# A change to a kernel

A Trainium2 kernel in raw Bass. Each change is traced through the code before it is run; then its result is given, and at the end why.

## The inputs

From the reference program:

~~~python
kernel_name = 'mk_gnn_preln_d2_gnn_r8_3ab9ff'
~~~

The reference program's inputs, by name, type and shape:

~~~text
x: float32 [12500, 64]
src: int32 [400000]
dst: int32 [400000]
edge_attr_64: float32 [400000, 64]
edge_weight: float32 [400000]
L0_gnn_W: float32 [64, 64]
L0_gnn_b: float32 [64]
L1_gnn_global_attr: float32 [512, 64]
L1_gnn_W1: float32 [192, 64]
L1_gnn_b1: float32 [64]
L1_gnn_W2: float32 [64, 64]
L1_gnn_b2: float32 [64]
L1_gnn_W3: float32 [64, 64]
L1_gnn_b3: float32 [64]
L1_gnn_g1: float32 [64]
L1_gnn_bt1: float32 [64]
L1_gnn_g2: float32 [64]
L1_gnn_bt2: float32 [64]
L1_gnn_g3: float32 [64]
L1_gnn_bt3: float32 [64]
~~~

## The kernel

This version passes the check below. Parts that the changes do not touch are left out, as marked.

~~~python
import concourse.bass as bass
from concourse import mybir
from contextlib import ExitStack
N = 12500
E = 400000
D = 64
P = 128
B = -(-N // P)
LAST = N - (B - 1) * P
NPAD = B * P
W = D + 1
T = 25
TT = E // P
CS = TT // T
ST = 5
KS = T // ST
KB = ST * B
UB = 5
HU = 7
HV = 16
HT = 15
# ... lines 22 to 24 left out
HR = HU * HT
HC = HV * HT
# ... lines 27 to 29 left out
TA = 18
NT = (E - EG) // P
NB = NT // TA
SPAN = 7
KEY = SPAN * B
KH = KEY // 2
RA = TA * SPAN
BI = 5
NI = CS // UB - 2
TB = BI * TA
# ... lines 40 to 66 left out
def gnn_kernel(nc, x, src, dst, ea, ew, w0, b0, gattr, w1, b1, w2, b2, w3, b3, g1, bt1, g2, bt2, g3, bt3, out):
    f32, bf16, f16, i32 = mybir.dt.float32, mybir.dt.bfloat16, mybir.dt.float16, mybir.dt.int32
    ALU, ACT, AX = mybir.AluOpType, mybir.ActivationFunctionType, mybir.AxisListType
# ... lines 70 to 85 left out
    with ctx:
        def sb(name, shape, dt=f32):
            return ctx.enter_context(nc.sbuf_tensor(name, shape, dt))
        def sem(name):
            return ctx.enter_context(nc.semaphore(name))
        VT = sb("VT", [P, (B + 1) * P])
        AT = sb("AT", [P, (B + 1) * P])
        Hs = sb("Hs", [P, B * D])
        S1 = sb("S1", [P, HP // 2 + 1 + UB * T * W])
# ... lines 95 to 101 left out
        EB = HP // 2 + 1
# ... lines 103 to 113 left out
        cmask = AT[0:HR, 12230:12230 + HC]
# ... lines 115 to 132 left out
        sel_u = sb("sel_u", [HR, HU])
        row_u = sb("row_u", [P, 2])
# ... lines 135 to 137 left out
        pick = sb("pick", [HU, HU, 2])
        nrow = sb("nrow", [1, B])
        src_c = sb("src_c", [P, UB, T], i32)
        sidx = sb("sidx", [P, UB, T], i32)
# ... lines 142 to 151 left out
        iota_i = sb("iota_i", [P, P], i32)
        iota_f = sb("iota_f", [P, P])
        iota_b = sb("iota_b", [P, P], bf16)
        mod_i = sb("mod_i", [P, P], i32)
        pid_i = sb("pid_i", [P, 1], i32)
        pid_f = sb("pid_f", [P, 1])
        pmod_i = sb("pmod_i", [P, 1], i32)
        pmod_f = sb("pmod_f", [P, 1])
        ident = sb("ident", [P, P])
        fold = sb("fold", [P, P])
        before = sb("before", [P, P])
        before_h = sb("before_h", [P, P], f16)
        last_row = sb("last_row", [P, P])
        ones = sb("ones", [P, P])
# ... lines 166 to 175 left out
        tmm_i = sb("tmm_i", [NB, 2, TA], i32)
        tmm_f = sb("tmm_f", [NB, 2, TA])
# ... lines 178 to 188 left out
        arow_i = sb("arow_i", [TB, 3, P], i32)
        ahl_i = sb("ahl_i", [TB, 2, P], i32)
        arow = sb("arow", [TB, 5, P])
        aw_b = sb("aw_b", [TB, P], bf16)
        abase_i = sb("abase_i", [TB, 1], i32)
        abase = sb("abase", [TB, 1])
        abatch = sb("abatch", [TB, BI])
        batch_of = sb("batch_of", [TB, BI])
        acol = sb("acol", [P, 2 * TB])
        pj_i = sb("pj_i", [P, 1], i32)
        pj_f = sb("pj_f", [P, 2])
# ... lines 200 to 203 left out
        rown = sb("rown", [P, BI])
        roh = sb("roh", [P, P])
        MT_sb = sb("MT_sb", [P, RA])
        M_sb = sb("M_sb", [P, D])
        tile_of = sb("tile_of", [TB, RA])
        slot_of = sb("slot_of", [P, 1])
# ... lines 210 to 213 left out
        tio_i = S1[0:TB, EB + 1800:EB + 1800 + RA].bitcast(i32)
        slot_i = S1[:, EB + 2000:EB + 2000 + RA].bitcast(i32)
        slot_f = S1[:, EB + 2200:EB + 2200 + RA]
        slot_m = S1[:, EB + 2400:EB + 2400 + RA]
        mod_f = S1[:, EB + 2600:EB + 2600 + P]
        rt_i = S1[:, EB + 2800:EB + 2800 + 2 * HR].rearrange("p (k n) -> p k n", k=2).bitcast(i32)
        rt_f = S1[:, EB + 3050:EB + 3050 + 2 * HR].rearrange("p (k n) -> p k n", k=2)
        ct_i = S1[:, EB + 3300:EB + 3300 + HC].bitcast(i32)
        cmul = VT[0:HR, DB + 1000:DB + 1000 + HC]
# ... lines 223 to 243 left out
        MT_ps = [PS[n * D:(n + 1) * D, 5 * 512:5 * 512 + RA] for n in range(2)]
        MT_all = bank(5, RA)
        small_ps = PS[:, 3 * 512 + 448:3 * 512 + 464]
        M_ps = PS[0:RA, 3 * 512 + 128:3 * 512 + 192]
        aT_ps = bank(6, 5 * TB).rearrange("p (n t) -> p n t", t=TB)
        ab_ps = PS[0:RA, 6 * 512 + 5 * TB:6 * 512 + 5 * TB + BI]
        aw_ps = bank(3, P, D)
        iota_ps = bank(4, P)
        cnt_ps = bank(5, HC, HR)
        cntT_ps = bank(6, HU, HV * ST)
        ex_ps = bank(7, HV * ST, HU)
        tot_ps = PS[0:HU, 7 * 512 + 100:7 * 512 + 101]
        rb_ps = PS[0:HU, 7 * 512 + 102:7 * 512 + 103]
        row_ps = bank(4, (B + 1) * ST, 2)
# ... lines 258 to 272 left out
        s_src = sem("src_loaded")
# ... lines 274 to 277 left out
        s_const = sem("constants_ready")
# ... lines 279 to 297 left out
        s_bp2 = sem("pair_tables_product")
        s_pt = sem("pair_tables_ready")
        s_O = sem("bucket_one_hots_ready")
        s_L = sem("chunk_starts_product")
        s_R = sem("chunk_ends_ready")
# ... lines 303 to 308 stand in the diff
        s_sc = [sem(f"edge_rows_scattered_{q}") for q in range(UB)]
        s_ip = sem("iota_in_psum")
        s_mw = sem("chunk_weighted")
        s_xc = sem("centred")
        s_sq = sem("squared")
# ... lines 314 to 319 left out
        s_Hs = sem("h_table_rows_in_sbuf")
# ... lines 321 to 331 left out
        s_ap = sem("tile_weights_product")
        s_ke = sem("tile_weights_in_sbuf")
# ... lines 334 to 342 left out
        s_wp = sem("chunk_product")
        s_wa = sem("chunk_added")
# ... lines 345 to 348 left out
        s_pa = sem("pair_added")
# ... lines 350 to 359 left out
        s_fok = sem("extra_buffers_free")
# ... lines 361 to 363 left out
        s_fm = sem("extra_product")
# ... lines 365 to 384 left out
        cuts = [2 + (2 * UB - 2) * i // NG for i in range(NG + 1)]
        block = ctx.enter_context(nc.Block())
        @block.sync
        def _(sp):
# ... lines 389 to 396 left out
            def load_batches(g, b, nb):
                sp.wait_ge(s_ak, g)
                for n in range(3):
                    a = tile_v[n][ds(b * TA, nb * TA), :]
                    sp.dma_start(arow_i[0:nb * TA, n, :], a.bitcast(i32) if n == 2 else a).then_inc(s_al, 16)
            def load_chunk(c, q):
                for to, a in zip((gsrc_i, gdst_i, gew), chunk_of):
                    sp.dma_start(to[:, q, 0:TG], a[ds(c * P, P), :]).then_inc(s_gm[q], 16)
            def refill(c, q, rounds):
                sp.wait_ge(s_sc[q], 16 * T * rounds)
                load_rows(c, q)
            sp.dma_start(src_i, src_v).then_inc(s_src, 16)
            sp.wait_ge(s_zero, 1)
            sp.dma_start(units_v[E // UT:NU * P, :], zrow).then_inc(s_da, 16)
            load_x(X1)
            for n, w in enumerate((w0, w1[0:D, :], w1[D:2 * D, :], w2, w3)):
                for o in (0, D):
                    sp.dma_start(Wd[o:o + D, n, o:o + D], w).then_inc(s_w, 16)
            sp.dma_start(Wo[:, D:P], w1[D:2 * D, :]).then_inc(s_w, 16)
# ... lines 416 to 422 left out
            sp.dma_start(brow[:, :], b0.rearrange("(o d) -> o d", o=1).broadcast_to([P, D])).then_inc(s_w, 16)
            load_chunk(0, 0)
            load_chunk(1, 1)
            for n in range(3):
# ... lines 427 to 432 stand in the diff
            sp.dma_start(dst_rest, dst_batches).then_inc(s_da, 16)
            hv = h_tab.rearrange("(b p) d -> p b d", p=P)
            for i in range(NG):
                if 0 < i <= UB:
                    refill(UB + i - 1, i - 1, 1)
                sp.wait_ge(s_Hs, i + 2)
                sp.dma_start(hv[:, i * GB:(i + 1) * GB, :],
                             Hs[:, i * GC:(i + 1) * GC].rearrange("p (b d) -> p b d", d=D)).then_inc(s_Ho[i % 2], 16)
                if i == 1:
# ... lines 442 to 446 left out
                    with nc.allow_non_contiguous_dma(reason="one row for all partitions"):
                        sp.dma_start(bases[:, :], base_d.rearrange("(o c) f -> o (c f)", o=1).broadcast_to([P, 2 * RB])).then_inc(s_bl, 16)
            load_batches(1, 1, BI)
            with sp.Fori(0, NI - 1) as i:
                load_batches(i + 2, BI * i + BI + 1, BI)
                for j in range(BI):
                    refill(UB * i + 2 * UB + j, j, i + 2)
            load_batches(NI + 1, NB - BI, BI)
            for j in range(BI):
                refill(UB * NI + UB + j, j, NI + 1)
            sp.wait_ge(s_pt, 1)
            for q in range(UB):
                sp.wait_ge(s_sc[q], 16 * T * (NI + 2))
# ... lines 460 to 465 left out
            def next_chunk(c, q):
                sp.wait_ge(s_wp, c + 1)
# ... lines 468 to 470 left out
            with sp.Fori(0, NL) as i:
# ... lines 472 to 477 left out
            for c in range(2 * NL + 2, CA):
                next_chunk(c, c % 2)
                if c == 2 * NL + 2:
# ... lines 481 to 487 left out
                    with nc.allow_non_contiguous_dma(reason="one row for 64 partitions"):
                        for q in range(2):
                            sp.dma_start(Hs[q * D:(q + 1) * D, :].rearrange("p (j n) -> p j n", n=P),
                                         rec_d.rearrange("o (j q n) -> o q j n", q=2, n=P)[:, q].broadcast_to([D, B // 2, P])).then_inc(s_rl, 16)
            sp.wait_ge(s_zero, 2)
            load_x(X2)
            sp.wait_ge(s_wa, CA + 2)
            extra = sp.value_load(nf_i[0:1, 0:1], min_val=0, max_val=CS)
            with sp.If(extra > 0), sp.Fori(0, extra) as i:
                sp.wait_ge(s_fok, i + 1)
# ... lines 498 to 509 left out
        def _(pool):
            g = nc.gpsimd
            g.iota(iota_i[:, :], pattern=[[1, P]], base=0, channel_multiplier=0)
            g.iota(pid_i[:, :], pattern=[[0, 1]], base=0, channel_multiplier=1)
            g.iota(iotar_i.rearrange("p (b s) -> p b s", s=ST), pattern=[[1, B], [0, ST]], base=0, channel_multiplier=0)
            g.iota(iotak_i, pattern=[[1, KEY]], base=0, channel_multiplier=0)
            g.iota(iotap_i, pattern=[[1, NP]], base=0, channel_multiplier=0)
            g.iota(node_i, pattern=[[1, B]], base=1, channel_multiplier=B)
            g.iota(tio_i.rearrange("p (t d) -> p t d", d=SPAN), pattern=[[1, TA], [0, SPAN]], base=0, channel_multiplier=0)
            g.iota(rt_i[:, 0, :], pattern=[[1, HU], [0, HT]], base=0, channel_multiplier=0)
# ... lines 520 to 530 stand in the diff
            def gather(c, q, rounds):
                pool.wait_ge(s_gm[q], 48 * rounds)
                pool.wait_ge(s_wp, c + 1)
                pool.sem_inc(s_pace, 1)
                for t in range(TG):
# ... lines 536 to 542 stand in the diff
            pool.wait_ge(s_sc[1], 16 * T * (NI + 2))
            pool.wait_ge(s_O, KS * CS + KS)
            pool.wait_ge(s_Ho[0], 16 * 4)
            pool.wait_ge(s_Ho[1], 16 * 3)
            with pool.Fori(0, CA // 2) as i:
# ... lines 548 to 550 left out
            pool.wait_ge(s_wa, CA + 2)
            extra = pool.value_load(nf_i[0:1, 0:1], min_val=0, max_val=CS)
            with pool.If(extra > 0), pool.Fori(0, extra) as i:
                pool.wait_ge(s_fl, 48 * i + 48)
                pool.sem_inc(s_pace, 1)
                for t in range(T):
                    pool.indirect_dma_start(
                        out=xgat[:, t * D:(t + 1) * D], out_offset=None, in_=h_tab,
# ... lines 559 to 565 stand in the diff
            def square(n, xc, sq):
                act.wait_ge(s_xc, n + 1)
                nc.scalar.activation(sq, xc, ACT.Square).then_inc(s_sq, 1)
            def deviation(n, q):
                act.wait_ge(s_var, n + 1)
                nc.scalar.activation(ln_r[:, q, :], ln_v[:, q, :], ACT.Sqrt, bias=eps_t[:, :], scale=1.0 / D).then_inc(s_std, 1)
            def transposed_h(n, hT):
                act.wait_ge(s_hTp, n + 1)
                nc.scalar.copy(hT, T_all).then_inc(s_hTs, 1)
            def next_starts(m):
                act.wait_ge(s_R, m + 1)
# ... lines 577 to 582 stand in the diff
            column(2, 2, 1)
            next_starts(1)
            for q in range(3, UB):
                column(q, q, 1)
            square(0, xc1[:, 0, :], sq1[:, 0, :])
            for i in range(NG):
# ... lines 589 to 595 left out
                if 0 < i <= UB:
                    column(UB + i - 1, i - 1, 2)
            def tile_weights(b, k):
                for h in range(2):
                    act.wait_ge(s_ap, 2 * (TA * b + k) + h + 5)
                    nc.scalar.copy(A_out[:, h * (B // 2):(h + 1) * (B // 2), k * SPAN:(k + 1) * SPAN],
                                   A_ps[(2 * k + h) % 3].rearrange("p (h d) -> p h d", d=SPAN)).then_inc(s_ke, 1)
# ... lines 603 to 605 left out
            def batch_columns(b):
                act.wait_ge(s_Mp, b + 1)
                nc.scalar.copy(M_sb[0:RA, :], M_ps).then_inc(s_Ms, 1)
            def tiles(b, before):
                batch_rows(before)
                for k in range(TA):
                    tile_weights(b, k)
                    if k == 2:
                        batch_columns(before)
            for k in range(TA):
                tile_weights(0, k)
            with act.Fori(0, NI) as i:
                for j in range(BI):
                    column(UB * i + 2 * UB + j, j, i + 3)
                    next_starts(UB * i + 2 * UB + j)
                    tiles(BI * i + j + 1, BI * i + j)
# ... lines 622 to 630 left out
            def pair(p, j, rounds):
# ... lines 632 to 634 left out
                nc.scalar.drain()
                act.wait_ge(s_pa, p)
                for t in range(UT):
                    nc.scalar.activation(poh[:, j % PR, t * P:(t + 1) * P], iota_f[:, :], ACT.Abs,
                                         bias=nprel[:, MADE[j] % 2, t:t + 1])
                nc.scalar.drain()
                nc.scalar.activation(poh[:, j % PR, :], poh[:, j % PR, :], ACT.Relu, bias=ones[:, 0:1],
# ... lines 642 to 647 left out
            with act.Fori(0, NL) as i:
# ... lines 649 to 701 left out
        def _(dve):
            V = nc.vector
            def fence():
                V.drain()
# ... lines 706 to 716 left out
            V.memset(ones[:, :], 1.0)
            V.drain().then_inc(s_zero, 1)
            dve.wait_ge(s_iota, 1)
            V.tensor_copy(iota_f[:, :], iota_i[:, :])
            V.tensor_copy(iota_b[:, :], iota_i[:, :])
# ... lines 722 to 724 left out
            V.tensor_copy(rt_f, rt_i)
            V.memset(hots_u[0][:, :, 0, :], 1.0)
            V.memset(hots_u[1][:, :, 0, :], 1.0)
            V.memset(hi_b[:, TT:HP], -1.0)
            V.memset(v_b[:, TT:HP], -1.0)
# ... lines 730 to 786 stand in the diff
                    up = V.tensor_tensor(rank_ps[(k + 1) % 2], rank_ps[k % 2], O[:, k, :], ALU.add)
                    if k == KS - 1:
                        up.then_inc(s_R, 1)
                    hot = O[:, k, :].rearrange("p (b s) -> p s b", s=ST)
                    ranks_of = rank_ps[k % 2].rearrange("p (b s) -> p s b", s=ST)
                    for s in range(ST):
                        done = V.tensor_tensor_reduce(out=Xr[:, s * B:(s + 1) * B], in0=hot[:, s, :], in1=ranks_of[:, s, :],
                                                      scale=1.0, scalar=0.0, op0=ALU.mult, op1=ALU.add,
                                                      accum_out=at[:, k * ST + s:k * ST + s + 1])
# ... lines 796 to 804 stand in the diff
            V.tensor_scalar(v_i, src_i, 7, HV - 1, ALU.arith_shift_right, ALU.bitwise_and)
            fence()
            V.tensor_copy(v_b[:, 0:TT], v_i)
            V.drain().then_inc(s_vb, 1)
            dve.wait_ge(s_hb, 1)
            for i in range(HS):
# ... lines 811 to 813 left out
                v_g = v_b[:, t0:t1].rearrange("p (g t) -> p g t", t=HT)
                if i >= 2:
                    dve.wait_ge(s_hp, i - 1)
                for u in range(1, HU):
                    V.tensor_scalar(hots_u[i % 2][:, 0:n, u, :], hi_g, HV * u - 0.5, None, ALU.is_ge)
# ... lines 819 to 824 stand in the diff
            fence()
            V.tensor_reduce(csum[:, :].rearrange("p (v s) -> p v s", s=ST),
                            cmul.rearrange("p (v r s) -> p v s r", v=HV, s=ST), AX.X, ALU.add).then_inc(s_cs2, 1)
            dve.wait_ge(s_ct, 1)
            V.tensor_copy(cntT[:, :], cntT_ps).then_inc(s_ctT, 1)
# ... lines 830 to 832 left out
            V.tensor_copy(tot_u[:, 1:2], rb_ps)
            fence()
            V.tensor_scalar(off_u[:, :], ex_ps, tot_u[:, 1:2], None, ALU.add).then_inc(s_ou, 1)
            dve.wait_ge(s_ob, 1)
# ... lines 837 to 843 stand in the diff
            V.tensor_reduce(mm_i[0:CA, 1:2], dst_all, AX.X, ALU.max)
            V.tensor_reduce(tmm_i[:, 0, :], tiles_b, AX.X, ALU.min)
            V.tensor_reduce(tmm_i[:, 1, :], tiles_b, AX.X, ALU.max)
            fence()
            V.tensor_copy(mm_f[0:CA, :], mm_i[0:CA, :])
            V.tensor_copy(tmm_f[:, :, :], tmm_i[:, :, :])
            V.tensor_reduce(bmm_i[:, 0:1], tmm_i[:, 0, :], AX.X, ALU.min)
            V.tensor_reduce(bmm_i[:, 1:2], tmm_i[:, 1, :], AX.X, ALU.max)
            fence()
            V.tensor_copy(bmm_f[:, :], bmm_i[:, :])
            V.tensor_tensor(tmm_f[:, 1, :], tmm_f[:, 1, :], tmm_f[:, 0, :], ALU.subtract)
            V.tensor_copy(base_f[0:CA, 0:1], mm_f[0:CA, 0:1])
            V.tensor_tensor(mm_f[0:CA, 1:2], mm_f[0:CA, 1:2], mm_f[0:CA, 0:1], ALU.subtract)
            fence()
            V.tensor_copy(base_f[0:NB, 1:2], bmm_f[:, 0:1])
            V.tensor_reduce(badf[0:NB, 0:1], tmm_f[:, 1, :], AX.X, ALU.max)
            V.tensor_tensor(badf[0:NB, 1:2], bmm_f[:, 1:2], bmm_f[:, 0:1], ALU.subtract)
            V.tensor_scalar(badf[0:CA, 2:3], mm_f[0:CA, 1:2], float(P) - 0.5, None, ALU.is_gt)
            fence()
            V.tensor_copy(base_w[:, :], base_f[:, :])
            V.tensor_scalar(badf[0:NB, 0:1], badf[0:NB, 0:1], float(SPAN) - 0.5, None, ALU.is_gt)
            V.tensor_scalar(badf[0:NB, 1:2], badf[0:NB, 1:2], float(P) - 0.5, None, ALU.is_gt)
            V.drain().then_inc(s_bs, 1)
            V.tensor_tensor(badf[:, 0:1], badf[:, 0:1], badf[:, 1:2], ALU.add)
            fence()
            V.tensor_tensor(badf[:, 3:4], badf[:, 0:1], badf[:, 2:3], ALU.add)
            V.drain().then_inc(s_nw, 1)
            def mean_and_centre(xg, xc):
                V.tensor_reduce(ln_s[:, :], by_block(xg), AX.X, ALU.add)
                fence()
                V.tensor_scalar(ln_m[:, :], ln_s[:, :], 1.0 / D, None, ALU.mult)
                fence()
                V.tensor_tensor(by_block(xc), by_block(xg), ln_m[:, :].unsqueeze(2).broadcast_to([P, GB, D]),
                                ALU.subtract).then_inc(s_xc, 1)
            def normalise(n, q, xc, sq, hg):
                dve.wait_ge(s_sq, n + 1)
                V.tensor_reduce(ln_v[:, q, :], by_block(sq), AX.X, ALU.add).then_inc(s_var, 1)
                scale(n, q, xc, hg)
            def scale(n, q, xc, hg):
# ... lines 883 to 885 left out
                V.scalar_tensor_tensor(out=by_block(hg), in0=by_block(xc), scalar=0.0,
                                       in1=ln_q[:, :].unsqueeze(2).broadcast_to([P, GB, D]),
                                       op0=ALU.max, op1=ALU.mult).then_inc(s_h, 1)
            def table_rows(i):
                dve.wait_ge(s_Hp, i + 1)
                V.tensor_tensor(by_block(Hs[:, i * GC:(i + 1) * GC]), by_block(V_all),
                                brow[:, :].unsqueeze(1).broadcast_to([P, GB, D]), ALU.add).then_inc(s_Hs, 1)
# ... lines 893 to 895 left out
            for i in range(NG):
                if i + 1 < NG:
                    mean_and_centre(X1[:, (i + 1) * GC:(i + 2) * GC], xc1[:, (i + 1) % 2, :])
                for m in range(cuts[i], cuts[i + 1]):
                    ranks(m, m % UB, m % 2, freed=16 * T if m >= UB else None)
# ... lines 901 to 904 left out
            starts = orow[:, :].rearrange("p (b s) -> p b s", s=ST)[:, :, 0]
            V.tensor_tensor(nrow[:, :], starts[:, 1:B + 1], starts[:, 0:B], ALU.subtract).then_inc(s_nr, 1)
# ... lines 907 to 911 left out
            V.tensor_tensor(stf[:, 1:2], stf[:, 0:1], nbk[:, :], ALU.add)
            V.tensor_scalar(stf[:, 2:3], nbk[:, :], 0.5, None, ALU.is_gt)
            fence()
            V.tensor_scalar(sti[:, 1:2], stf[:, 1:2], 1.0, None, ALU.subtract)
            fence()
            V.tensor_single_scalar(sti[:, 2:3], sti[:, 0:1], UNIT - 1, ALU.bitwise_and)
            V.tensor_single_scalar(sti[:, 1:2], sti[:, 1:2], 10, ALU.arith_shift_right)
            fence()
            V.tensor_single_scalar(sti[:, 0:1], sti[:, 0:1], 10, ALU.arith_shift_right)
# ... lines 921 to 924 left out
            V.tensor_scalar(stf[:, 6:7], stf[:, 4:5], 0.5, None, ALU.is_gt)
            fence()
            V.scalar_tensor_tensor(out=stf[:, 3:4], in0=stf[:, 3:4], scalar=1.0, in1=stf[:, 5:6],
                                   op0=ALU.add, op1=ALU.subtract)
            V.tensor_tensor(stf[:, 6:7], stf[:, 6:7], stf[:, 2:3], ALU.mult)
            fence()
            V.tensor_tensor(stf[:, 3:4], stf[:, 3:4], stf[:, 2:3], ALU.mult)
            V.drain().then_inc(s_cn, 1)
            dve.wait_ge(s_cu, 1)
            V.tensor_copy(stf[:, 4:5], cum_ps)
            V.tensor_tensor(stf[:, 7:8], cum_ps, stf[:, 3:4], ALU.add)
            fence()
            V.tensor_scalar(c1, iotap_f, stf[:, 7:8], None, ALU.is_ge)
            V.tensor_scalar(c2, iotap_f, stf[:, 4:5], stf[:, 6:7], ALU.is_ge, ALU.mult)
            V.drain().then_inc(s_cc, 1)
            dve.wait_ge(s_bp2, 1)
            V.tensor_scalar(bases2[:, :], beta_ps, float(P), 1.0, ALU.mult, ALU.add)
            V.tensor_scalar(beta_i, beta_ps[0:1, :], float(P), None, ALU.mult)
            V.tensor_tensor(iotap_f[32:33, :], iotap_f[32:33, :], dup_ps[32:33, :], ALU.subtract)
            fence()
            V.tensor_scalar(tau_i, iotap_f[32:33, :], float(NU - 1), float(P), ALU.min, ALU.mult)
            V.drain().then_inc(s_pt, 1)
            dve.wait_ge(s_cum, 1)
            V.tensor_scalar(outs[:, :], small_ps[:, 6:7], 0.5, OUTSIDE, ALU.is_gt, ALU.mult)
            V.tensor_scalar(nf_f[:, :], small_ps[0:1, 6:7], 0.5, float(CS), ALU.is_gt, ALU.mult)
            V.tensor_tensor(bias[:, 0:1], small_ps[:, 1:2], vecs[:, 0:1], ALU.add).then_inc(s_b1, 1)
# ... lines 951 to 954 left out
            def keys(g, nt):
                dve.wait_ge(s_al, 48 * g + 48)
                V.tensor_reduce(abase_i[0:nt, :], arow_i[0:nt, 1, :], AX.X, ALU.min)
                V.tensor_single_scalar(ahl_i[0:nt, 0, :], arow_i[0:nt, 0, :], 7, ALU.arith_shift_right)
                V.tensor_single_scalar(ahl_i[0:nt, 1, :], arow_i[0:nt, 0, :], P - 1, ALU.bitwise_and)
# ... lines 960 to 967 left out
                V.tensor_scalar(arow[0:nt, 0, :], arow[0:nt, 0, :], abase[0:nt, :], outs[0:nt, :], ALU.subtract, ALU.add)
                V.tensor_scalar(abatch[0:nt, :], batch_of[0:nt, :], abase[0:nt, :], None, ALU.mult)
                V.tensor_tensor(arow[0:nt, 3, :], w, arow[0:nt, 2, :], ALU.subtract)
                fence()
                V.scalar_tensor_tensor(out=arow[0:nt, 0, :], in0=ahl_i[0:nt, 0, :], scalar=float(SPAN), in1=arow[0:nt, 0, :],
                                       op0=ALU.mult, op1=ALU.add)
# ... lines 974 to 977 left out
                V.tensor_tensor(arow[0:nt, 3, :], arow[0:nt, 3, :], arow[0:nt, 4, :], ALU.subtract).then_inc(s_ak, 1)
            def columns(g, b, nb):
                dve.wait_ge(s_at, g + 1)
                V.tensor_copy(acol[:, :].rearrange("p (n t) -> p n t", t=TB)[:, :, 0:nb * TA], aT_ps[:, 0:2, 0:nb * TA])
                V.tensor_scalar(rown[0:RA, 0:nb], ab_ps[:, 0:nb], slot_of[0:RA, :], None, ALU.add)
                fence()
                V.tensor_tensor(rown[0:RA, 0:nb], rown[0:RA, 0:nb],
                                bases[0:RA, :].rearrange("p (c f) -> p f c", f=2)[:, 1, ds(b, nb)], ALU.subtract)
                fence()
            def add_batch(b):
# ... lines 988 to 990 left out
                V.tensor_tensor(a, a, aw_ps, ALU.add)
            def tiles(b, j, before=None):
                for k in range(TA):
                    t = j * TA + k
                    if before is not None or k:
                        dve.wait_ge(s_ap, 2 * (TA * b + k))
                    V.tensor_scalar(khot[:, k % 3, :], iota_k[:, :], acol[:, t:t + 1], None, ALU.is_equal)
                    V.scalar_tensor_tensor(out=wlo[:, k % 3, :, :], in0=iota_b[:, :].unsqueeze(1).broadcast_to([P, 3, P]),
                                           scalar=acol[:, TB + t:TB + t + 1], in1=aT_ps[:, 2:5, t:t + 1].broadcast_to([P, 3, P]),
                                           op0=ALU.is_equal, op1=ALU.mult).then_inc(s_kh, 1)
                    if k == 9:
                        if before is not None:
                            add_batch(before)
                        V.tensor_scalar(roh[0:RA, :], iota_f[0:RA, :], rown[0:RA, j:j + 1], None, ALU.is_equal).then_inc(s_ro, 1)
            keys(0, TA)
# ... lines 1006 to 1008 left out
            with dve.Fori(0, NI) as i:
                for j in range(BI):
# ... lines 1011 to 1013 left out
                    ranks(UB * i + 2 * UB + j, j, j % 2, freed=16 * T * i + 32 * T)
                    if j == 0:
                        columns(i + 1, b, BI)
# ... lines 1017 to 1020 left out
            V.tensor_copy(iota_ps, iota_i[:, :])
            fence()
            def chunk(c, q, rounds):
# ... lines 1024 to 1026 left out
                V.tensor_scalar(drel[:, 0:TG], drel[:, 0:TG], bases[:, ds(2 * c, 1)], outs[:, :], ALU.subtract, ALU.add)
                fence()
                dve.wait_ge(s_wp, c + 2)
                V.tensor_tensor(S_oh.rearrange("p (t i) -> p t i", i=P),
                                iota_ps.unsqueeze(1).broadcast_to([P, TG, P]),
                                drel[:, 0:TG].unsqueeze(2).broadcast_to([P, TG, P]), ALU.is_equal).then_inc(s_S, 1)
            def add_chunk(c):
                to = dve.value_load(bases_i[0:1, ds(2 * c, 1)], min_val=0, max_val=N - 1)
                dve.wait_ge(s_wp, c + 3)
                a = AT[0:D, ds(to, P)]
                V.tensor_tensor(a, a, win_ps[0][0:D, :], ALU.add)
                fence()
                V.tensor_tensor(a, a, win_ps[0][D:P, :], ALU.add)
                V.drain().then_inc(s_wa, 1)
            def add_chunk_odd(c):
                to = dve.value_load(bases_i[0:1, ds(2 * c, 1)], min_val=0, max_val=N - 1)
                dve.wait_ge(s_wp, c + 3)
                a = AT[0:D, ds(to, P)]
                V.tensor_tensor(a, a, win_ps[1][0:D, :], ALU.add)
                fence()
                V.tensor_tensor(a, a, win_ps[1][D:P, :], ALU.add)
                V.drain().then_inc(s_wa, 1)
            def pair(p, j, rounds):
                q = j % LR
                dve.wait_ge(s_ld[q], 16 * rounds)
                V.tensor_scalar(prel[:, MADE[j] % 2, :], ld[:, q, :, D], bases2[:, ds(p, 1)], None, ALU.subtract)
                fence()
                V.tensor_tensor(poh[:, j % PR, :].rearrange("p (t i) -> p t i", i=P),
                                iota_ps.unsqueeze(1).broadcast_to([P, UT, P]),
                                prel[:, MADE[j] % 2, :].unsqueeze(2).broadcast_to([P, UT, P]), ALU.is_equal).then_inc(s_oh, 1)
            def add_pair(p, j):
# ... lines 1058 to 1060 left out
                V.tensor_tensor(a, a, pair_ps[j % 3], ALU.add)
                V.drain().then_inc(s_pa, 1)
            for q in range(UB):
                dve.wait_ge(s_sc[q], 16 * T * (NI + 2))
# ... lines 1065 to 1068 left out
            with dve.Fori(0, NL) as i:
# ... lines 1070 to 1084 left out
            V.drain().then_inc(s_vt, 1)
            def edge_part(i):
                for h in range(2):
                    dve.wait_ge(s_ep, 2 * i + h + 1)
                    V.tensor_tensor(VT[:, 2 * i * GC + h * H0:2 * i * GC + H0 + h * H1], E_ps[i % 2][h],
                                    Hs[:, i * GC + h * H0:i * GC + H0 + h * H1], ALU.mult).then_inc(s_em, 1)
            for c in range(2 * NL + 1, CA):
                (add_chunk_odd if c % 2 == 0 else add_chunk)(c - 1)
                chunk(c, c % 2, c // 2 + 1)
                if c == 2 * NL + 1:
# ... lines 1095 to 1099 left out
                    V.tensor_tensor(cnt_s[:, :], cnt_s[:, :], node_f[:, :], ALU.mult).then_inc(s_rc, 1)
# ... lines 1101 to 1104 left out
                if c == 2 * NL + 4:
# ... lines 1106 to 1109 left out
                    V.drain().then_inc(s_zero, 1)
            add_chunk(CA - 1)
            extra = dve.value_load(nf_i[0:1, 0:1], min_val=0, max_val=CS)
            with dve.If(extra > 0), dve.Fori(0, extra) as i:
# ... lines 1114 to 1116 left out
                V.tensor_tensor(rows, rows, gew[:, 0, :].unsqueeze(2).broadcast_to([P, T, D]), ALU.mult)
                V.tensor_copy(drel[:, :], gdst_i[:, 0, :])
                fence()
                with dve.Fori(0, B) as j:
                    dve.wait_ge(s_fm, i * B + j + 1)
                    V.tensor_tensor(Sx.rearrange("p (t i) -> p t i", i=P), iota_f[:, :].unsqueeze(1).broadcast_to([P, T, P]),
                                    drel[:, :].unsqueeze(2).broadcast_to([P, T, P]), ALU.is_equal).then_inc(s_fs, 1)
                    dve.wait_ge(s_fm, i * B + j + 2)
                    V.tensor_scalar(drel[:, :], drel[:, :], float(P), None, ALU.subtract)
                    a = AT[0:D, ds(j * P, P)]
                    V.tensor_tensor(a, a, f_ps, ALU.add)
                    fence()
                V.drain().then_inc(s_fok, 1)
            V.drain().then_inc(s_rest, 1)
            dve.wait_ge(s_in, 64)
            def centre(i):
                xg = X2[:, i * GC:(i + 1) * GC]
                dve.wait_ge(s_at2, i + 1)
                V.tensor_tensor(xg, xg, V_all, ALU.add).then_inc(s_na, 1)
# ... lines 1136 to 1138 left out
            for i in range(NG):
# ... lines 1140 to 1143 left out
                V.tensor_reduce(ln_v[:, q, :], by_block(sq2[:, q, :]), AX.X, ALU.add).then_inc(s_var, 1)
# ... lines 1145 to 1147 left out
            for n in range(3):
# ... lines 1149 to 1152 left out
                V.tensor_reduce(st[:, 0:1], sums[:, :], AX.X, ALU.add).then_inc(s_sum, 1)
                dve.wait_ge(s_tot, n + 1)
                V.tensor_scalar(st[:, 1:2], small_ps[:, 2:3], 1.0 / N, None, ALU.mult)
                V.tensor_scalar(st[:, 2:3], small_ps[:, 2:3], -1.0 / N, None, ALU.mult).then_inc(s_mean, 1)
                dve.wait_ge(s_dev, n + 1)
                V.tensor_tensor(st[:, 5:6], st[:, 3:4], st[:, 4:5], ALU.add).then_inc(s_vp, 1)
# ... lines 1159 to 1163 left out
                V.tensor_tensor(st[:, 9:10], st[:, 8:9], vecs[:, 3 + n:4 + n], ALU.mult)
                fence()
                V.tensor_tensor(st[:, 10:11], st[:, 9:10], st[:, 1:2], ALU.mult)
                fence()
                V.tensor_tensor(st[:, 11:12], vecs[:, 6 + n:7 + n], st[:, 10:11], ALU.subtract).then_inc(s_bn, 1)
                if n < 2:
                    V.tensor_scalar(Ws[:, :], Wd[:, 3 + n, :], st[:, 9:10], None, ALU.mult)
                    dve.wait_ge(s_bp, n + 1)
                    V.tensor_tensor(bias[:, n + 1:n + 2], small_ps[:, 4:5], vecs[:, n + 1:n + 2], ALU.add).then_inc(s_wr, 1)
            for i in range(NG):
                dve.wait_ge(s_yT, i + 1)
                V.tensor_tensor(o_rows[:, i, :], X2[:, i * GC:(i + 1) * GC], Y_ps[i % 2], ALU.add).then_inc(s_o, 1)
# ... lines 1176 to 1182 stand in the diff
                return last
            def table_product(i):
                pe.wait_ge(s_h, i + 1)
                transpose_h(hg1[:, i % 2, :]).then_inc(s_hTp, 1)
                pe.wait_ge(s_hTs, i + 1)
                pe.wait_ge(s_Hs, i + 1)
# ... lines 1189 to 1191 left out
            def starts_product(m, first=False):
                pe.wait_ge(s_O, KS * m + KS)
                if first:
                    mm(rank_ps[0], ones[0:1, :], starts_r[0:1, :], start=True, stop=False)
                else:
                    pe.wait_ge(s_X, m)
                    pe.wait_ge(s_nx, m)
                    mm(rank_ps[0], last_row[:, :], starts_r[:, :], start=True, stop=False)
                for k in range(KS):
                    last = mm(rank_ps[0], before_h[:, :], O[:, k, :], start=False, stop=(k == KS - 1))
                last.then_inc(s_L, 1)
            for i in range(HS):
                pe.wait_ge(s_hot, i + 1)
                groups = (min(HP, (i + 1) * HG) - i * HG) // HT
                for g in range(groups):
                    last = mm(cnt_ps, hots_u[i % 2][:, g, :, :].rearrange("p k t -> p (k t)"),
# ... lines 1208 to 1213 stand in the diff
            mm(ex_ps, cntT[:, :], before[0:HV * ST, 0:HV * ST], start=True, stop=True)
            mm(tot_ps, cntT[:, :], ones[0:HV * ST, 0:1], start=True, stop=True).then_inc(s_ex, 1)
            pe.wait_ge(s_tu, 1)
            mm(rb_ps, before[0:HU, 0:HU], tot_u[:, 0:1], start=True, stop=True).then_inc(s_rb, 1)
            pe.wait_ge(s_ou, 1)
            for u in range(HU):
                w = min(HV * ST, (B + 1) * ST - u * HV * ST)
                last = mm(row_ps[:, u * HV * ST:u * HV * ST + w], pick[:, u, :], off_u[:, 0:w], start=True, stop=True)
# ... lines 1222 to 1232 left out
            mm(st_ps[:, 0:1], orow[:, :].rearrange("p (b s) -> p b s", s=ST)[:, 0:B, 0], ones[0:1, 0:1], start=True, stop=True)
            mm(st_ps[:, 1:2], nrow[:, :], ones[0:1, 0:1], start=True, stop=True).then_inc(s_st, 1)
            pe.wait_ge(s_cn, 1)
            mm(cum_ps, before[0:B, 0:B], stf[:, 3:4], start=True, stop=True).then_inc(s_cu, 1)
            pe.wait_ge(s_cc, 1)
            mm(beta_ps, ones[0:B, :], c1, start=True, stop=True)
            mm(dup_ps, ones[0:B, :], c2, start=True, stop=True).then_inc(s_bp2, 1)
            pe.wait_ge(s_nw, 1)
            mm(small_ps[:, 6:7], ones[:, :], badf[:, 3:4], start=True, stop=True)
            mm(small_ps[:, 1:2], w1c[:, :], gcol[:, :], start=True, stop=True).then_inc(s_cum, 1)
            def transposed(g, nb):
                nt = nb * TA
                pe.wait_ge(s_ak, g + 1)
                mm(ab_ps[:, 0:nb], tile_of[0:nt, :], abatch[0:nt, 0:nb], start=True, stop=True)
                for n in range(5):
                    last = nc.tensor.transpose(aT_ps[:, n, 0:nt], arow[0:nt, n, :], ident[0:nt, 0:nt])
                last.then_inc(s_at, 1)
            def batch_columns(b):
                pe.wait_ge(s_MT, b + 1)
                mm(M_ps, MT_sb[:, :], fold[:, 0:D], start=True, stop=True).then_inc(s_Mp, 1)
            def batch_sum(b):
                pe.wait_ge(s_ro, b + 1)
                pe.wait_ge(s_Ms, b + 1)
                mm(aw_ps, M_sb[0:RA, :], roh[0:RA, :], start=True, stop=True).then_inc(s_aw, 1)
            def tiles(b, before=None, chunk=None):
                for k in range(TA):
                    pe.wait_ge(s_kh, TA * b + k + 1)
                    for h in range(2):
                        pe.wait_ge(s_ke, 2 * (TA * b + k) + h + 1)
# ... lines 1262 to 1264 left out
                        last.then_inc(s_ap, 1)
                    if before is not None and k == 1:
                        batch_columns(before)
                    if before is not None and k == 5:
                        batch_sum(before)
                    if chunk is not None and k == 8:
                        starts_product(chunk)
            def batch_rows(b, h0, h1):
                if h0 == 0:
                    pe.wait_ge(s_ke, 2 * TA * b + 2 * TA + 3)
                for h in range(h0, h1):
                    last = mm(MT_ps[h % 2], Hs[:, h * D:(h + 1) * D], A[:, h * RA:(h + 1) * RA], start=(h < 2), stop=(h >= B - 2))
# ... lines 1277 to 1280 left out
            with pe.Fori(0, NI) as i:
                for j in range(BI):
                    b = BI * i + j
                    batch_rows(b, 0, B // 7)
                    if j == 0:
                        transposed(i + 1, BI)
                    batch_rows(b, B // 7, B)
                    tiles(b + 1, b, UB * i + 2 * UB + j + 1)
# ... lines 1289 to 1291 left out
            def window(c, q):
                pe.wait_ge(s_S, c + 1)
                pe.wait_ge(s_mw, c + 1)
                pe.wait_ge(s_wa, c + 1)
# ... lines 1296 to 1299 left out
                last.then_inc(s_wp, 1)
            def pair(p, j, made):
                pe.wait_ge(s_oha if BY_ACT[j] else s_oh, made)
                pe.wait_ge(s_pa, p + 3)
# ... lines 1304 to 1309 left out
            with pe.Fori(0, NL) as i:
# ... lines 1311 to 1334 left out
            with pe.If(extra > 0), pe.Fori(0, extra) as i:
                with pe.Fori(0, B) as j:
# ... lines 1337 to 1339 left out
                    last.then_inc(s_fm, 1)
            pe.wait_ge(s_rest, 1)
            def node_sums(i):
                for b in range(GB):
                    last = nc.tensor.transpose(V_all[:, b * D:(b + 1) * D], AT[0:D, (i * GB + b) * P:(i * GB + b + 1) * P],
                                               ident[0:D, 0:D])
                last.then_inc(s_at2, 1)
            def first_layer(i):
# ... lines 1348 to 1350 left out
                for h in range(2):
# ... lines 1352 to 1354 left out
                    mm(Z_ps[0][h], ident[:, :], VT[:, 2 * i * GC + h * H0:2 * i * GC + H0 + h * H1],
# ... lines 1356 to 1364 left out
            for n in range(3):
# ... lines 1366 to 1373 left out
                mm(small_ps[:, 2:3], fold[:, :], st[:, 0:1], start=True, stop=True).then_inc(s_tot, 1)
                pe.wait_ge(s_vp, n + 1)
                mm(small_ps[:, 3:4], fold[:, :], st[:, 5:6], start=True, stop=True).then_inc(s_vtot, 1)
# ... lines 1377 to 1403 left out
~~~

## The check

Each version is built for the chip and then run in the instruction-level simulator with its race detector on. The run must end, and the outputs must be finite and agree with the reference within bounds. A version can fail by a data race, a semaphore race, a deadlock, NaN or inf, wrong values, a read of memory that it has not written, or a refusal by the build. The simulator fills memory that was never written with NaN and refuses most reads of bytes that still belong to an earlier tile. The race detector takes semaphore waits and drains, with what follows from them, as order. Queue order serves between TensorE's matmuls and transposes, except in the row-tile case below; on another engine it does not order a compute instruction's write after an earlier compute instruction's read, whatever the distance. It also counts as data races, when nothing orders them, two engines on one PSUM bank and 32-partition quadrant, reads included; two matmuls from different row tiles of one tiling mode into one bank and quadrant; and two Pool instructions in which different Q7 cores both read or both write the same 16 partitions, the cores being counted from each operand's start partition. A wait on an engine's compute instruction covers its earlier compute instructions. Most reads of SBUF or PSUM bytes last written under another tensor's name are refused, padding included.

## Change 1, to the kernel above

~~~diff
--- before.py
+++ after.py
@@ -303,6 +303,7 @@
         s_nx = sem("next_starts_in_sbuf")
         s_X = sem("ranks_taken")
         s_pos = sem("positions_ready")
+        s_p0 = sem("positions_of_a_first_step_ready")
         s_pace = sem("pool_passed_a_wait")
         s_col = sem("payload_column_ready")
         s_es = [sem(f"edge_rows_loaded_{q}") for q in range(UB)]
@@ -427,6 +428,7 @@
                 a = tile_v[n][0:TA, :]
                 sp.dma_start(arow_i[0:TA, n, :], a.bitcast(i32) if n == 2 else a).then_inc(s_al, 16)
             sp.wait_ge(s_vb, 1)
+            sp.wait_ge(s_const, 1)
             for q in range(UB):
                 load_rows(q, q)
             sp.dma_start(dst_all, dst_chunks).then_inc(s_da, 16)
@@ -520,11 +522,14 @@
             g.iota(rt_i[:, 1, :], pattern=[[0, HU], [1, HT]], base=0, channel_multiplier=0)
             g.iota(ct_i, pattern=[[0, HV], [1, HT]], base=0, channel_multiplier=0)
             g.iota(slot_i, pattern=[[0, TA], [1, SPAN]], base=0, channel_multiplier=0).then_inc(s_iota, 1)
-            def scatter(c, q):
-                pool.wait_ge(s_pos, c + 1)
+            def scatter(c, q, by_step=False):
+                if not by_step:
+                    pool.wait_ge(s_pos, c + 1)
                 pool.wait_ge(s_col, c + 1)
                 pool.sem_inc(s_pace, 1)
                 for t in range(T):
+                    if by_step and t % ST == 0:
+                        pool.wait_ge(s_p0, t // ST + 1)
                     pool.indirect_dma_start(
                         out=sorted_d, out_offset=bass.IndirectOffsetOnAxis(ap=sidx[:, q, t:t + 1], axis=0),
                         in_=es[:, q, t, :], in_offset=None).then_inc(s_sc[q], 16)
@@ -536,7 +541,9 @@
                     pool.indirect_dma_start(
                         out=gat[:, q, t * D:(t + 1) * D], out_offset=None, in_=h_tab,
                         in_offset=bass.IndirectOffsetOnAxis(ap=gsrc_i[:, q, t:t + 1], axis=0)).then_inc(s_g[q], 16)
-            with pool.Fori(0, NI + 2) as i:
+            for q in range(UB):
+                scatter(q, q, by_step=(q == 0))
+            with pool.Fori(1, NI + 2) as i:
                 for q in range(UB):
                     scatter(UB * i + q, q)
             pool.wait_ge(s_sc[0], 16 * T * (NI + 2))
@@ -559,7 +566,6 @@
                         in_offset=bass.IndirectOffsetOnAxis(ap=gsrc_i[:, 0, t:t + 1], axis=0)).then_inc(s_fd, 16)
         @block.scalar
         def _(act):
-            act.wait_ge(s_const, 1)
             def column(c, q, rounds):
                 act.wait_ge(s_es[q], 32 * rounds)
                 nc.scalar.activation(es[:, q, :, D], src_c[:, q, :], ACT.Identity, bias=ones[:, 0:1]).then_inc(s_col, 1)
@@ -577,6 +583,7 @@
                 nc.scalar.copy(starts_r[:, :], rank_ps[KS % 2]).then_inc(s_nx, 1)
             act.wait_ge(s_hi, 1)
             nc.scalar.copy(hi_b[:, 0:TT], hi_i).then_inc(s_hb, 1)
+            act.wait_ge(s_const, 1)
             column(0, 0, 1)
             column(1, 1, 1)
             next_starts(0)
@@ -730,57 +737,59 @@
             V.tensor_copy(node_f[:, :], node_i)
             V.tensor_copy(pid_f[:, :], pid_i[:, :])
             V.tensor_copy(slot_f, slot_i)
-            V.tensor_single_scalar(mod_i[:, :], iota_i[:, :], D - 1, ALU.bitwise_and)
-            V.tensor_single_scalar(pmod_i[:, :], pid_i[:, :], D - 1, ALU.bitwise_and)
-            V.tensor_scalar(pj_i[:, :], pid_i[:, :], 57, None, ALU.mult)
-            fence()
-            V.tensor_single_scalar(pj_i[:, :], pj_i[:, :], 10, ALU.arith_shift_right)
-            fence()
-            V.tensor_copy(pj_f[:, 0:1], pj_i[:, :])
-            fence()
-            V.scalar_tensor_tensor(out=pj_f[:, 1:2], in0=pj_f[:, 0:1], scalar=-float(TA), in1=pid_f[:, :],
-                                   op0=ALU.mult, op1=ALU.add)
-            V.tensor_scalar(batch_of[:, :], iota_f[0:TB, 0:BI], pj_f[0:TB, 0:1], None, ALU.is_equal)
-            fence()
-            V.tensor_copy(mod_f, mod_i[:, :])
-            V.tensor_copy(pmod_f[:, :], pmod_i[:, :])
-            V.tensor_scalar(ident[:, :], iota_f[:, :], pid_f[:, :], None, ALU.is_equal)
-            V.tensor_scalar(before[:, :], iota_f[:, :], pid_f[:, :], None, ALU.is_gt)
-            V.tensor_scalar(before_h[:, :], iota_f[:, :], pid_f[:, :], None, ALU.is_gt)
-            V.tensor_scalar(last_row[:, :], ones[:, :], pid_f[:, :], float(P - 1), ALU.mult, ALU.is_equal)
-            V.tensor_scalar(tile_of[:, :], tio_i, pj_f[0:TB, 1:2], None, ALU.is_equal)
-            V.tensor_scalar(slot_m, iota_f[:, 0:RA], pid_f[:, :], None, ALU.is_equal)
-            fence()
-            V.tensor_copy(pick[:, :, :], ident[0:HU, 0:HU].unsqueeze(2).broadcast_to([HU, HU, 2]))
-            V.tensor_tensor(rt_f, rt_f, slot_m[:, 0:HR].unsqueeze(1).broadcast_to([P, 2, HR]), ALU.mult)
-            fence()
-            V.tensor_reduce(row_u[:, :], rt_f, AX.X, ALU.add)
-            fence()
-            V.tensor_scalar(cmask, ct_i[0:HR, :], row_u[0:HR, 1:2], None, ALU.is_equal)
-            V.tensor_scalar(sel_u[:, :], iota_f[0:HR, 1:HU + 1], row_u[0:HR, 0:1], None, ALU.is_equal)
-            fence()
-            V.scalar_tensor_tensor(out=sel_u[:, :], in0=iota_f[0:HR, 0:HU], scalar=row_u[0:HR, 0:1], in1=sel_u[:, :],
-                                   op0=ALU.is_equal, op1=ALU.subtract)
-            V.tensor_scalar(fold[:, :], mod_f, pmod_f[:, :], None, ALU.is_equal)
-            V.tensor_tensor(slot_m, slot_m, slot_f, ALU.mult)
-            fence()
-            V.tensor_reduce(slot_of[:, :], slot_m, AX.X, ALU.add)
-            V.drain().then_inc(s_const, 1)
-            V.drain().then_inc(s_ap, 4)
-            V.drain().then_inc(s_ke, 3)
-            V.drain().then_inc(s_Hs, 1)
-            V.drain().then_inc(s_wp, 2)
-            V.drain().then_inc(s_wa, 2)
-            V.drain().then_inc(s_pa, 5)
-            V.drain().then_inc(s_fok, 1)
-            V.drain().then_inc(s_fm, 1)
+            def constants():
+                V.tensor_single_scalar(mod_i[:, :], iota_i[:, :], D - 1, ALU.bitwise_and)
+                V.tensor_single_scalar(pmod_i[:, :], pid_i[:, :], D - 1, ALU.bitwise_and)
+                V.tensor_scalar(pj_i[:, :], pid_i[:, :], 57, None, ALU.mult)
+                fence()
+                V.tensor_single_scalar(pj_i[:, :], pj_i[:, :], 10, ALU.arith_shift_right)
+                fence()
+                V.tensor_copy(pj_f[:, 0:1], pj_i[:, :])
+                fence()
+                V.scalar_tensor_tensor(out=pj_f[:, 1:2], in0=pj_f[:, 0:1], scalar=-float(TA), in1=pid_f[:, :],
+                                       op0=ALU.mult, op1=ALU.add)
+                V.tensor_scalar(batch_of[:, :], iota_f[0:TB, 0:BI], pj_f[0:TB, 0:1], None, ALU.is_equal)
+                fence()
+                V.tensor_copy(mod_f, mod_i[:, :])
+                V.tensor_copy(pmod_f[:, :], pmod_i[:, :])
+                V.tensor_scalar(ident[:, :], iota_f[:, :], pid_f[:, :], None, ALU.is_equal)
+                V.tensor_scalar(before[:, :], iota_f[:, :], pid_f[:, :], None, ALU.is_gt)
+                V.tensor_scalar(before_h[:, :], iota_f[:, :], pid_f[:, :], None, ALU.is_gt)
+                V.tensor_scalar(last_row[:, :], ones[:, :], pid_f[:, :], float(P - 1), ALU.mult, ALU.is_equal)
+                V.tensor_scalar(tile_of[:, :], tio_i, pj_f[0:TB, 1:2], None, ALU.is_equal)
+                V.tensor_scalar(slot_m, iota_f[:, 0:RA], pid_f[:, :], None, ALU.is_equal)
+                fence()
+            def constants_used_from_counting():
+                V.tensor_copy(pick[:, :, :], ident[0:HU, 0:HU].unsqueeze(2).broadcast_to([HU, HU, 2]))
+                V.tensor_tensor(rt_f, rt_f, slot_m[:, 0:HR].unsqueeze(1).broadcast_to([P, 2, HR]), ALU.mult)
+                fence()
+                V.tensor_reduce(row_u[:, :], rt_f, AX.X, ALU.add)
+                fence()
+                V.tensor_scalar(cmask, ct_i[0:HR, :], row_u[0:HR, 1:2], None, ALU.is_equal)
+                V.tensor_scalar(sel_u[:, :], iota_f[0:HR, 1:HU + 1], row_u[0:HR, 0:1], None, ALU.is_equal)
+                fence()
+                V.scalar_tensor_tensor(out=sel_u[:, :], in0=iota_f[0:HR, 0:HU], scalar=row_u[0:HR, 0:1], in1=sel_u[:, :],
+                                       op0=ALU.is_equal, op1=ALU.subtract)
+                V.tensor_scalar(fold[:, :], mod_f, pmod_f[:, :], None, ALU.is_equal)
+                V.tensor_tensor(slot_m, slot_m, slot_f, ALU.mult)
+                fence()
+                V.tensor_reduce(slot_of[:, :], slot_m, AX.X, ALU.add)
+                V.drain().then_inc(s_const, 1)
+                V.drain().then_inc(s_ap, 4)
+                V.drain().then_inc(s_ke, 3)
+                V.drain().then_inc(s_Hs, 1)
+                V.drain().then_inc(s_wp, 2)
+                V.drain().then_inc(s_wa, 2)
+                V.drain().then_inc(s_pa, 5)
+                V.drain().then_inc(s_fok, 1)
+                V.drain().then_inc(s_fm, 1)
             def one_hots(m):
                 for k in range(KS):
                     V.tensor_tensor(O[:, k, :].rearrange("p (b s) -> p b s", s=ST),
                                     iota_r[:, :].rearrange("p (b s) -> p b s", s=ST),
                                     hi_b[:, ds(m * T + k * ST, ST)].unsqueeze(1).broadcast_to([P, B, ST]),
                                     ALU.is_equal).then_inc(s_O, 1)
-            def ranks(m, q, n, freed=None):
+            def ranks(m, q, n, freed=None, by_step=False):
                 dve.wait_ge(s_L, m + 1)
                 at = pos_f[:, n, :]
                 for k in range(KS):
@@ -796,9 +805,14 @@
                     if k == KS - 1:
                         done.then_inc(s_X, 1)
                     fence()
+                    if by_step:
+                        V.tensor_copy(sidx[:, q, k * ST:(k + 1) * ST], at[:, k * ST:(k + 1) * ST]).then_inc(s_p0, 1)
                 if freed is not None:
                     dve.wait_ge(s_sc[q], freed)
-                V.tensor_copy(sidx[:, q, :], at).then_inc(s_pos, 1)
+                if by_step:
+                    V.drain().then_inc(s_pos, 1)
+                else:
+                    V.tensor_copy(sidx[:, q, :], at).then_inc(s_pos, 1)
                 one_hots(m + 1)
             dve.wait_ge(s_src, 16)
             V.tensor_single_scalar(hi_i, src_i, 7, ALU.arith_shift_right).then_inc(s_hi, 1)
@@ -819,6 +833,9 @@
                 for v in range(HV):
                     last = V.tensor_scalar(hots_v[i % 2][:, 0:n, v, :], v_g, float(v), None, ALU.is_equal)
                 last.then_inc(s_hot, 1)
+                if i == 1:
+                    constants()
+            constants_used_from_counting()
             one_hots(0)
             dve.wait_ge(s_hp, HS)
             V.tensor_tensor(cmul, cnt_ps, cmask, ALU.mult)
@@ -837,7 +854,7 @@
             V.tensor_copy(starts_r[0:1, :], row_ps[0:1, 0:KB])
             V.tensor_copy(orow[:, :], row_ps[0:1, :]).then_inc(s_dig, 1)
             for m in range(2):
-                ranks(m, m, m)
+                ranks(m, m, m, by_step=(m == 0))
             dve.wait_ge(s_da, 48)
             tiles_b = dst_rest.rearrange("b (t e) -> b t e", e=P)
             V.tensor_reduce(mm_i[0:CA, 0:1], dst_all, AX.X, ALU.min)
@@ -1176,7 +1193,6 @@
         @block.tensor
         def _(pe):
             mm = nc.tensor.matmul
-            pe.wait_ge(s_const, 1)
             def transpose_h(hg):
                 for j in range(GP):
                     last = nc.tensor.transpose(T_ps[j], hg[:, j * P:(j + 1) * P], ident[:, :])
@@ -1208,6 +1224,7 @@
                               hots_v[i % 2][:, g, :, :].rearrange("p k t -> p (k t)"),
                               start=(i == 0 and g == 0), stop=(i == HS - 1 and g == groups - 1))
                 last.then_inc(s_hp, 1)
+            pe.wait_ge(s_const, 1)
             pe.wait_ge(s_cs2, 1)
             mm(cntT_ps, csum[:, :], sel_u[:, :], start=True, stop=True).then_inc(s_ct, 1)
             pe.wait_ge(s_ctT, 1)
~~~

### Trace

1. The hunks in order.
 - New semaphore `s_p0`.
 - SP: `sp.wait_ge(s_const, 1)` after the `s_vb` wait, ahead of `load_rows`.
 - Pool `scatter`: a `by_step` form waits `s_p0` at every fifth column and skips `s_pos`. The first five chunks are unrolled, and the loop starts at 1.
 - ACT: the `s_const` wait moves from the top to after the `hi_b` copy.
 - DVE: the constants become two functions. `constants()` runs inside the counting loop at `i == 1`, and `constants_used_from_counting()` runs after the loop. The credit drains for `s_ap`, `s_ke`, `s_Hs`, `s_wp`, `s_wa`, `s_pa`, `s_fok` and `s_fm` move with them.
 - DVE `ranks`: `by_step` writes `sidx` in five parts.
 - PE: the `s_const` wait moves after the counting matmuls.

2. Does the later `s_const` close a cycle? The chain to it runs as follows. DVE finishes `v_b`, then `dve.wait_ge(s_hb, 1)`. ACT raises `s_hb` after `act.wait_ge(s_hi, 1)`, and DVE raises `s_hi` right after `dve.wait_ge(s_src, 16)`. ACT's own `s_const` wait now stands after the line with `.then_inc(s_hb, 1)`, so ACT does not block DVE; had it stayed at the top, it would have.
 In the loop, trip 2 waits `dve.wait_ge(s_hp, 1)`. PE raises `s_hp` after `pe.wait_ge(s_hot, i + 1)`, and its `s_const` wait now follows that loop. SP has sent `src_i` before any wait. After the last trip DVE runs the second function without waiting. No cycle is printed.

3. What do ACT and PE touch before their moved waits? ACT reads `hi_i` and writes `hi_b[:, 0:TT]`. The DVE memset goes to `hi_b[:, TT:HP]`, and the `s_hi` increment comes later on DVE. PE reads `hots_u`/`hots_v` and writes `cnt_ps` in bank 5. The `s_hot` wait covers DVE's earlier writes, including the memset of row 0 of `hots_u`. Neither engine reads `ident`, `before`, `sel_u` or `ones` there. PE's first reader is `mm(cntT_ps, csum[:, :], sel_u[:, :], ...)`, after `s_const` and `s_cs2`. The constants touch no PSUM, so bank 5 gets no second engine.

4. Is every constant produced with order on DVE itself? In `constants()` the inputs `iota_f` and `pid_f` were written long before, with the drains around `v_b` between; `iota_i` is Pool's, behind `dve.wait_ge(s_iota, 1)`. Its internal fences are the old ones. It ends in `fence()`, so `pick` reading `ident` and `rt_f` times `slot_m` see finished writes. In the second function `row_u` is fenced before `cmask` and `sel_u` read it, and `sel_u` is fenced before it is combined with itself. `drain().then_inc(s_const, 1)` follows `slot_of`. `cmul` reads `cmask` after nine drains. All old pairs keep their fence.

5. The S1 scratch lives longer. `slot_m` spans EB+2400 to EB+2526, `rt_f` EB+3050 to EB+3260, `ct_i` EB+3300 to EB+3540. S1 holds `UB * T * W` = 5·25·65 = 8125 words past EB, sized for the edge rows that `load_rows` delivers. Can a load land on live scratch? Previously `s_vb` implied the constants; now it does not, since they run after it. The added `sp.wait_ge(s_const, 1)` stands directly before `load_rows(q, q)`, and `s_const` is raised by a drain after the last scratch read. ACT's `column` writes into `es` come after the loads. The `dst_all` and `dst_rest` loads follow on the same queue.

6. Could anything written between the old and new places overlap the scratch: `hi_i`, `v_i`, `v_b`, `hots_v`? Their definitions are left out (lines 103 to 113, 115 to 132), so this cannot be settled from print. `hots_u` row 0 was set before the old constants while `rt_f` and `slot_f` were live. `cmask` already had to survive the counting loop. No printed line shows an overlap.

7. Step form of `ranks(0, 0, 0, by_step=True)`. KS = T // ST = 25 // 5 = 5. At k = 0 five reductions write `at[:, 0:5]`, a fence follows, then `V.tensor_copy(sidx[:, 0, 0:5], at[:, 0:5]).then_inc(s_p0, 1)`. At k = 2 columns 10 to 15 give value 3, and at k = 4 columns 20 to 25 give 5. The copy is fp32 to i32, as the full copy was. Next-k writes of `at` use other columns, so there is no write after read. `ranks(2, 2, 0)` rewrites `pos_f[:, 0, :]` only after later drains. `freed` is None for m = 0. `V.drain().then_inc(s_pos, 1)` gives `s_pos` = 1, and m = 1 gives 2, so the count stays one per chunk.

8. Pool side, chunk 0: it waits `s_col >= 1`, then at t = 0, 5, 10, 15, 20 waits `s_p0` >= 1 to 5. Column t belongs to step t // 5, so the written column is covered each time. At t = 7 the column written at k = 1 is read under the wait of t = 5, which is right. While Pool reads columns 0 to 4, DVE writes 5 to 9 of the same slot: disjoint bytes. The GPSIMD queue's DMA reads `es[:, 0, t, :]`, ordered by `s_col`, whose ACT instruction followed the `s_es` wait.
 Is `sidx[:, 0, :]` overwritten early? m = 5 has `freed=16 * T` = 400 on `s_sc[0]`, which 25 scatters reach only when all have landed; the Trainium skill's DMA page says the full increment means the data landed.

9. Counts. Unrolled q = 1 to 4 wait `s_pos` 2 to 5. `pool.Fori(1, NI + 2)` starts at c = 5 and ends at i = 24, c = 124. CS = 3125 // 25 = 125 and NI = 23, so 25 rounds give `s_sc[q]` 16·25·25, equal to `16 * T * (NI + 2)`. `s_pace` still has one increment per scatter. `s_p0` has only DVE increments, in order, so no wait can be met by a different one.

10. The later credits. The waits on `s_ap`, `s_ke`, `s_wp`, `s_wa` and `s_pa` belong to later phases, behind DVE products such as `s_kh` or `s_O`. DVE adds the credits before `one_hots(0)`. SP's `s_Hs` waits (i + 2) need DVE's `table_rows` too. No engine meets a credit before its drain, and none needs it to let DVE arrive.

11. Does Pool blocking on a step starve DVE? `ranks(0)` needs `s_L` from PE and nothing from Pool. `ranks(1)` likewise has no `freed`. Pool lags freely.

12. Weighing: the riskiest new access is `load_rows` onto S1 while the constants still read it, closed by `sp.wait_ge(s_const, 1)`. Next is the stepwise `sidx` read, closed by `pool.wait_ge(s_p0, t // ST + 1)`. The remaining doubt is the unseen aliasing of `v_i`, `hi_i` and `hots_v`, and HS being at least 2. The forecast is a pass.

Verdict before the run: it passes the check (chance of passing: 83 in 100).

### Result

The version passed the check. It also gave the right result on a Trainium2 chip.

## Why change 1 passed

A near version failed with a data race:

~~~text
RaceCondition: Single-core race (core 0)
WRITE(S1) without proper synchronization with prior op READ(S1) which is DVE instruction #84, but this WRITE is only synchronized with DVE instructions through #26. The current op is SDMA packets on HWDGE queue of SP (qSPDynamicHW) engines 0,1,2,3,4,5,6,7,8,9,10,11,12,13,14,15 (#49 on engine 0).
[cut]
~~~

From that version to this one:

~~~diff
--- before.py
+++ after.py
@@ -408,5 +408,4 @@
                 load_rows(c, q)
             sp.dma_start(src_i, src_v).then_inc(s_src, 16)
-            sp.wait_ge(s_src, 16)
             sp.wait_ge(s_zero, 1)
             sp.dma_start(units_v[E // UT:NU * P, :], zrow).then_inc(s_da, 16)
@@ -430,4 +429,5 @@
                 sp.dma_start(arow_i[0:TA, n, :], a.bitcast(i32) if n == 2 else a).then_inc(s_al, 16)
             sp.wait_ge(s_vb, 1)
+            sp.wait_ge(s_const, 1)
             for q in range(UB):
                 load_rows(q, q)
~~~

The risky place is SP's `load_rows(q, q)`. Step 5's count puts `slot_m`, `rt_f` and `ct_i` within the 8125 words of `S1` past `EB` that hold edge rows. Before the change the constants stood ahead of `V.drain().then_inc(s_vb, 1)`, so SP's wait on `s_vb` covered their reads. The change moves them into and after the counting loop, past that drain, so `s_vb` no longer covers them. `sp.wait_ge(s_const, 1)` does: DVE raises `s_const` by a drain after `V.tensor_reduce(slot_of[:, :], slot_m, AX.X, ALU.add)`, the last scratch read.

The near version lacks that wait. Its message names a WRITE(S1) on SP's queue after a READ(S1) by DVE instruction #84, the write being ordered only through DVE #26. It does not name the pair; likely #26 belongs to the `s_vb` point and #84 to a moved constant.

The added wait makes no cycle, because the printed waits of DVE ahead of `s_const` are on `s_iota`, `s_src`, `s_hb` and `s_hp`: Pool raises the first after its iotas, SP sends `src_i` before any wait of its own, and ACT's and PE's own `s_const` waits now follow the instructions that raise the other two. The rule, from the check and the message, is that only waits and drains order a DMA write after another engine's earlier read.

The trace in hindsight. The forecast was right. Step 5 decided it: it asked whether a load can land on live scratch and closed it with the added wait; the near version's message confirms that danger. No conclusion of a step is false, but step 6 is wrong in one detail: `slot_f` was not yet live when row 0 of `hots_u` was set, since `V.tensor_copy(slot_f, slot_i)` stands after those memsets. The recounts hold: RA is 126, HR is 105, HC is 240, CS is 125, NI is 23, and the last chunk is 124. Step 6 left open aliasing of `hi_i`, `v_i` and `hots_v`, whose definitions are left out; step 7 took `pos_f` as fp32 from an unprinted definition. The pass reports no race or wrong value from any of these on this input, and step 12's doubt that HS is at least 2 closes too, since otherwise `constants()` would never run.

To carry over. When instructions move past a semaphore that a DMA waits on, list the scratch they still read or write in the DMA's target, and check that a wait on a later drain or compute instruction of their engine stands before the DMA and that raising it needs nothing queued behind that wait.
